# A change to a kernel

A Trainium2 kernel in Tile for eight cores. Each change is traced through the code before it is run; then its result is given, and at the end why.

## The inputs

From the reference program:

~~~python
kernel_name = 'mk_decoder_postln_d1_seqx_r4_b69df2'
~~~

The reference program's inputs, by name, type and shape, before any split over the cores:

~~~text
x: bfloat16 [4, 1024, 256]
ctx_1024: bfloat16 [4, 77, 256]
L0_attn_Wq: bfloat16 [256, 256]
L0_attn_bq: bfloat16 [256]
L0_attn_Wk: bfloat16 [256, 64]
L0_attn_bk: bfloat16 [64]
L0_attn_Wv: bfloat16 [256, 64]
L0_attn_bv: bfloat16 [64]
L0_attn_Wo: bfloat16 [256, 256]
L0_attn_bo: bfloat16 [256]
L0_xattn_Wq: bfloat16 [256, 256]
L0_xattn_bq: bfloat16 [256]
L0_xattn_Wk: bfloat16 [256, 256]
L0_xattn_bk: bfloat16 [256]
L0_xattn_Wv: bfloat16 [256, 256]
L0_xattn_bv: bfloat16 [256]
L0_xattn_Wo: bfloat16 [256, 256]
L0_xattn_bo: bfloat16 [256]
L0_ffn_w1: bfloat16 [1024, 256]
L0_ffn_b1: bfloat16 [1024]
L0_ffn_w2: bfloat16 [256, 1024]
L0_ffn_b2: bfloat16 [256]
~~~

## The kernel

This version passes the check below. Parts that the changes do not touch are left out, as marked.

~~~python
import numpy as np
from concourse import mybir, bass
from concourse.masks import make_identity
ALU = mybir.AluOpType
ACT = mybir.ActivationFunctionType
AX = mybir.AxisListType
BF = mybir.dt.bfloat16
F32 = mybir.dt.float32
F16 = mybir.dt.float16
PSUM = bass.MemoryType.PSUM
RG = [list(range(8))]
NK = 77
def input_shard_spec():
    return {
        "x": (("core_a", "core_b"), None, None),
        "ctx_1024": (("core_a", "core_b"), None, None),
    }
def _rope_table():
    inv = (1.0 / 10000.0 ** (np.arange(0, 16, 2, dtype=np.float32) / np.float32(16))).astype(np.float32)
    fr = np.arange(1024, dtype=np.float32)[:, None] * inv[None, :]
    c, s = np.cos(fr).T, np.sin(fr).T
    t = np.concatenate([c, -c, -s, s], 0)
    return np.tile(t, (4, 1)).astype(np.float16)
def _sel():
    d = np.zeros((128, 4, 128), np.float32)
    for g in range(4):
        for rep in range(8):
            for j in range(16):
                d[32 * g + j, g, rep * 16 + j] = 1
                d[32 * g + 16 + j, g, rep * 16 + j] = 1
    return d.reshape(128, 512)
def _selc():
    d = np.zeros((128, 64), np.float32)
    for i in range(128):
        if i % 32 < 16:
            d[i, 16 * (i // 32) + i % 32] = 1
            d[i + 16, 16 * (i // 32) + i % 32] = 1
    return d
def _nblk():
    d = np.zeros((128, 3, 24), np.float32)
    for k in range(3):
        for i in range(128):
            d[i, k, 8 * k + i // 16] = 1
    return d.reshape(128, 72)
def _headmask():
    m = np.zeros((128, 10, 16), np.float32)
    for r in range(16 * NK):
        m[r % 128, r // 128, r // NK] = 1
    return m.reshape(128, 160)
def kernel(tc, ins, outs):
# ... lines 51 to 56 left out
    A = lambda n: ins["L0_attn_" + n]
    X = lambda n: ins["L0_xattn_" + n]
    W = lambda n: ins["L0_ffn_" + n]
# ... lines 60 to 77 left out
    with tc.sbuf_pool(name="const", bufs=1) as cp, \
         tc.tile_pool(name="work", bufs=2) as wk, \
         tc.tile_pool(name="ps", bufs=2, space=PSUM) as ps:
        def T(shape, dt, name, tag=None):
            return cp.tile(shape, dt, name=name, tag=tag or name)
        def MP(shape, dt, name="m"):
            return ps.tile(shape, dt, name=name, tag="m", bufs=2)
        def SP(shape, dt, name="s"):
            return ps.tile(shape, dt, name=name, tag="s", bufs=2)
        V, S, P, PE = nc.vector, nc.scalar, nc.gpsimd, nc.tensor
# ... lines 88 to 104 left out
        b1_r = T([8, 128], BF, "b1_r")
        b2_r = T([1, 256], BF, "b2_r")
        nc.sync.dma_start(out=xs[:, 0:4, :], in_=xv[:, 0:4, :])
        nc.scalar.dma_start(out=tab[:], in_=tab_d[:])
# ... lines 109 to 133 left out
        nc.sync.dma_start(out=b1_r[:], in_=W("b1").rearrange("(t p) -> t p", p=128))
        nc.sync.dma_start(out=b2_r[:], in_=W("b2")[None, :])
        nc.scalar.preload_act_table_set("exp_and_others")
        tb = lambda n: tab[:, offs[n][0]:offs[n][1]]
# ... lines 138 to 140 left out
        hm = tb("hm").rearrange("p (a b) -> p a b", b=16)
        ones = T([1, 512], BF, "ones")
        V.memset(ones[:], 1.0)
        onesf = T([1, 128], F32, "onesf")
        V.memset(onesf[:], 1.0)
# ... lines 146 to 165 left out
        at = T([128, 2, 1280], BF, "at")
        engines = {mybir.EngineType.Activation, mybir.EngineType.PE}
        ms = tc.manual_schedule(engines=engines)
        ms.__enter__()
        dz = T([128, 512], BF, "dz")
        V.memset(dz[:], 0.0)
        dps = ps.tile([128, 512], F32, name="dps", tag="dps", bufs=1)
        def warm(n, k=1):
            for _ in range(k):
                PE.matmul(dps[:, 0:n], lhsT=dz[:, 0:128], rhs=dz[:, 0:n], start=True, stop=True)
        warm(512, 7)
        def permute(eng, dst, src, n):
            s = src.rearrange("p (h j two) -> p h j two", j=8, two=2)
            d = dst.rearrange("p (h a j) -> p h a j", a=4, j=8)
            for a, o in ((0, 0), (1, 1), (2, 1), (3, 0)):
                eng.tensor_copy(d[:, :, a, :], s[:, :, :, o])
# ... lines 182 to 205 left out
        for hf in range(2):
            tp = SP([128, 2, 1024], BF, "tp")
            for c in range(2):
                for b in range(4):
# ... lines 210 to 213 left out
        bcol_p = ps.tile([128, 8], F32, name="bcol_p", tag="o", bufs=1)
        PE.matmul(bcol_p[:, 0:1], lhsT=bkp[:], rhs=ones[0:1, 0:1], start=True, stop=True)
        for g in range(4):
            PE.matmul(bcol_p[:, 1 + g:2 + g], lhsT=bqp[:, 128 * g:128 * g + 128], rhs=ones[0:1, 0:1], start=True, stop=True)
        V.tensor_copy(bcol[:, 0:5], bcol_p[:, 0:5])
        for hf in range(2):
            kp = MP([128, 512], F32, "kp")
            for c in range(2):
                PE.matmul(kp[:], lhsT=wkp[:, c, :], rhs=xT[:, c, hf * 512:hf * 512 + 512], start=(c == 0), stop=(c == 1))
            V.scalar_tensor_tensor(kcs[:, hf * 512:hf * 512 + 512], kp[:], bcol[:, 0:1], rope[:, hf * 512:hf * 512 + 512], op0=ALU.add, op1=ALU.mult)
        qps = []
        for g2 in range(2):
            qp = SP([128, 2, 512], F32, "qp")
            qps.append(qp)
            for i in range(2):
                g = 2 * g2 + i
                for c in range(2):
                    PE.matmul(qp[:, i, :], lhsT=wqp[:, c, 128 * g:128 * g + 128], rhs=xT[:, c, par_q], start=(c == 0), stop=(c == 1))
            if g2 == 0:
                ksq_p = ps.tile([128, 512], F32, name="ksq_p", tag="o", bufs=1)
# ... lines 234 to 236 left out
        def q_rope(g):
            V.scalar_tensor_tensor(qcs[:, g, :], qps[g // 2][:, g % 2, :], bcol[:, 1 + g:2 + g], rope[:, par_q], op0=ALU.add, op1=ALU.mult)
        def q_split(g):
            for a_ in range(2):
                V.tensor_scalar(qz[:, g, a_, :], qcs[:, g, :], haf[:, a_:a_ + 1], None, op0=ALU.mult)
        def k_rep(g, hf):
            krp = MP([128, 512], F32, "krp")
            PE.matmul(krp[:], lhsT=sel[:, g, :], rhs=kcs[:, hf * 512:hf * 512 + 512], start=True, stop=True)
            S.copy(krep[:, g, hf * 512:hf * 512 + 512], krp[:])
        def q_square(g2):
            qsq_p = SP([128, 512], F32, "qsq_p")
            for i in range(2):
                PE.matmul(qsq_p[64 * i:64 * i + 64, :], lhsT=selc, rhs=qcs[:, 2 * g2 + i, :], start=True, stop=True, tile_position=(0, 64 * i))
            S.activation(sq[:, g2, :], qsq_p[:], ACT.Square)
# ... lines 251 to 263 left out
        nrm_p = ps.tile([24, 512], F32, name="nrm_p", tag="o", bufs=1)
# ... lines 265 to 268 left out
        k_rep(2, 1)
        vp = SP([128, 8, 64], F32, "vp")
        for j in range(8):
            for c in range(2):
# ... lines 273 to 288 left out
        cb = T([128, 1], F32, "cb")
        V.tensor_scalar(cb[:], cb_p[:], -70.0, 70.0, op0=ALU.min, op1=ALU.add)
        P.tensor_copy(w1n[0:1, 0, 0:1], cb[0:1, :])
        P.tensor_copy(w2n[0:1, 0, 0:1], cb[0:1, :])
# ... lines 293 to 311 left out
        for t in range(10):
            n = min(128, 1232 - 128 * t)
            hw.append(((128 * t) // NK, (128 * t + n - 1) // NK + 1))
        def const_row(wmat, col0, brow, dst):
            p = MP([1, 256], F32, "crp")
            for c in range(2):
                PE.matmul(p[:], lhsT=bvc[:, col0 + c:col0 + c + 1], rhs=wmat[:, c, :], start=(c == 0), stop=False)
            PE.matmul(p[:], lhsT=ones[0:1, 0:1], rhs=brow[:], start=False, stop=True)
            V.tensor_copy(dst[:], p[:])
        def transpose_w(name):
            tp = MP([128, 2, 256], BF, "tpw")
            for ci in range(2):
                for co in range(2):
                    PE.transpose(tp[:, ci, 128 * co:128 * co + 128], xw[name][:, co, 128 * ci:128 * ci + 128], ident)
            V.tensor_copy(wT[name][:], tp[:])
        def setup_x():
            ctp = MP([128, 2, NK + 1], BF, "ctp")
            for c in range(2):
                PE.transpose(ctp[:, c, 0:NK], ctx[:, 128 * c:128 * c + 128], ident[0:NK, 0:NK])
            V.tensor_copy(ctxT[:], ctp[:, :, 0:NK])
            for c in range(2):
                P.tensor_copy(crep[:, c], ctxT[:, c:c + 1, :].broadcast_to([128, 16, NK]))
            yield
            transpose_w("Wk")
            yield
            xbc_p = MP([128, 4], F32, "xbc_p")
            for c in range(2):
                PE.matmul(xbc_p[:, c:c + 1], lhsT=xb["bk"][:, 128 * c:128 * c + 128], rhs=ones[0:1, 0:1], start=True, stop=True)
                PE.matmul(xbc_p[:, 2 + c:3 + c], lhsT=xb["bq"][:, 128 * c:128 * c + 128], rhs=ones[0:1, 0:1], start=True, stop=True)
            V.tensor_copy(xbk[:], xbc_p[:, 0:2])
            V.tensor_copy(xbq[:], xbc_p[:, 2:4])
            kxp = MP([128, 2, NK], F32, "kxp")
            for co in range(2):
                for c in range(2):
                    PE.matmul(kxp[:, co, :], lhsT=wT["Wk"][:, c, 128 * co:128 * co + 128], rhs=ctxT[:, c, :], start=(c == 0), stop=(c == 1))
            for co in range(2):
                V.tensor_scalar(kx[:, co, :], kxp[:, co, :], xbk[:, co:co + 1], None, op0=ALU.add)
            yield
            transpose_w("Wv")
            for co in range(2):
                V.tensor_tensor(kblk[:, co, 8 * co:8 * co + 8, :], kx[:, co:co + 1, :].broadcast_to([128, 8, NK]),
                                bmt.unsqueeze(2).broadcast_to([128, 8, NK]), ALU.mult)
                yield
            for c in range(2):
                for hf in range(2):
                    for o0 in range(0, 616, 308):
                        ap_ = MP([128, 308], F32, "ap_")
                        o1 = hf * 616 + o0
                        PE.matmul(ap_[:], lhsT=xw["Wq"][:, hf, 128 * c:128 * c + 128], rhs=kbf[:, hf, o1:o1 + 308], start=True, stop=True)
                        V.tensor_copy(at[:, c, o1:o1 + 308], ap_[:])
                        yield
            for c in range(2):
                P.tensor_tensor(at2[:, c, :], at[:, c, 0:1232], at[:, c, 0:1232], ALU.mult)
            V.tensor_reduce(vmx[:], vaug[:].rearrange("p j g d -> p (j g d)"), axis=AX.X, op=ALU.max, apply_absolute_value=True)
            V.tensor_scalar(vmx[:], vmx[:], 1e-5, None, op0=ALU.mult)
            yield 4
            ebp = MP([128, 20], F32, "ebp")
            for t in range(10):
                n = min(128, 1232 - 128 * t)
                for hf in range(2):
                    PE.matmul(ebp[0:n, t:t + 1], lhsT=kbf[:, hf, 128 * t:128 * t + n], rhs=xbq[:, hf:hf + 1], start=(hf == 0), stop=(hf == 1))
                for c in range(2):
                    PE.matmul(ebp[0:n, 10 + t:11 + t], lhsT=at2[:, c, 128 * t:128 * t + n], rhs=onecb[:], start=(c == 0), stop=(c == 1))
            V.memset(eb[:], 0.0)
            nb = T([128, 2, 10], F32, "nb")
            V.memset(nb[:], 0.0)
            ev = ebp[:].rearrange("p (a b) -> p a b", a=2)
            V.tensor_copy(nb[:, :, 0:9], ev[:, :, 0:9])
            V.tensor_copy(nb[0:80, :, 9:10], ev[0:80, :, 9:10])
            nb2 = T([128, 2], F32, "nb2")
            V.tensor_reduce(nb2[:], nb[:], axis=AX.X, op=ALU.max, apply_absolute_value=True)
            yield 2
            nbt = MP([2, 128], F32, "nbt")
            PE.transpose(nbt[:], nb2[:], identf[:])
            nb3 = T([2, 1], F32, "nb3")
            V.tensor_reduce(nb3[:], nbt[:], axis=AX.X, op=ALU.max)
            nb4 = T([2, 2], F32, "nb4")
            V.tensor_scalar(nb4[:], identf[0:2, 0:2], nb3[:], None, op0=ALU.mult)
            yield 2
            nbb = MP([128, 2], F32, "nbb")
            PE.matmul(nbb[:], lhsT=ones2[:], rhs=nb4[:], start=True, stop=True)
            V.tensor_scalar(cx[:, 1:2], nbb[:, 0:1], -0.25, -30.0, op0=ALU.mult, op1=ALU.min)
            V.tensor_scalar(cx[:, 1:2], cx[:, 1:2], 30.0, None, op0=ALU.add)
            V.tensor_copy(nb2[:, 1:2], nbb[:, 1:2])
            P.tensor_tensor(nb2[:, 0:1], nb2[:, 1:2], halfc[:], ALU.pow)
            yield 2
            V.tensor_scalar(cx[:, 0:1], nb2[:, 0:1], -16.1 * 1.01 / 4, -40.0, op0=ALU.mult, op1=ALU.min)
            V.tensor_scalar(cx[:, 0:1], cx[:, 0:1], 40.0, None, op0=ALU.add)
            S.activation(eb[:, 0:9], nb[:, 0, 0:9], ACT.Exp, bias=cx[:, 1:2], scale=0.25)
            S.activation(eb[0:80, 9:10], nb[0:80, 0, 9:10], ACT.Exp, bias=cx[0:80, 1:2], scale=0.25)
            V.tensor_tensor(hme[:], hm, eb[:].unsqueeze(2).broadcast_to([128, 10, 16]), ALU.mult)
            V.tensor_copy(vblk[:, :, :, 16], hme[:])
            yield
            crf = crep[:].rearrange("p c h j -> p c (h j)")
            for t in range(10):
                n = min(128, 1232 - 128 * t)
                h0, h1 = hw[t]
                nh = h1 - h0
                vp_ = MP([128, 48], F32, "vp_")
                for c in range(2):
                    PE.matmul(vp_[0:n, 0:16 * nh], lhsT=crf[:, c, 128 * t:128 * t + n], rhs=wT["Wv"][:, c, 16 * h0:16 * h1], start=(c == 0), stop=(c == 1))
                V.tensor_tensor(vblk[0:n, t, h0:h1, 0:16], vp_[0:n, 0:16 * nh].rearrange("p (h d) -> p h d", d=16),
                                hme[0:n, t, h0:h1].unsqueeze(2).broadcast_to([n, nh, 16]), ALU.mult)
                if t % 2 == 1:
                    yield
        def setup_rows():
            bvc_p = MP([128, 4], F32, "bvc_p")
            for c in range(2):
                PE.matmul(bvc_p[:, c:c + 1], lhsT=bvr[:, 128 * c:128 * c + 128], rhs=ones[0:1, 0:1], start=True, stop=True)
                PE.matmul(bvc_p[:, 2 + c:3 + c], lhsT=xb["bv"][:, 128 * c:128 * c + 128], rhs=ones[0:1, 0:1], start=True, stop=True)
            V.tensor_copy(bvc[:], bvc_p[:])
            yield
            transpose_w("Wo")
            yield
            const_row(wo_n, 0, bo_r, crow)
            yield
            const_row(wT["Wo"], 2, xb["bo"], xcrow)
            yield
            crb = MP([128, 256], F32, "crb")
            PE.matmul(crb[:], lhsT=ones[0:1, 0:128], rhs=crow[:], start=True, stop=True)
            V.tensor_copy(crow_b[:], crb[:])
            yield
            for t in range(4):
                P.tensor_tensor(x_res[:, t, :], x_own[:, t, :], crow_b[:], ALU.add)
        wmx = T([128, 8], F32, "wmx")
        s1 = T([128, 2], F32, "s1")
        s2 = T([128, 2], F32, "s2")
        MAGIC = 1536.0
        def quant(eng, dst, src, inv, tmp):
            eng.tensor_scalar(tmp, src, inv, MAGIC, op0=ALU.mult, op1=ALU.add)
            eng.tensor_scalar(dst, tmp, MAGIC, None, op0=ALU.subtract)
        def global_scale(col, name, r):
            tp_ = MP([1, 128], F32, "gs_t")
            PE.transpose(tp_[:], col, identf[:])
            sc = T([1, 3], F32, name + "_sc")
            V.tensor_reduce(sc[:, 2:3], tp_[:], axis=AX.X, op=ALU.max)
            V.tensor_scalar(sc[:, 0:1], sc[:, 2:3], 1e-6, 1.0 / 127.0, op0=ALU.max, op1=ALU.mult)
            V.reciprocal(sc[:, 1:2], sc[:, 0:1])
            yield 3
            bp = MP([128, 2], F32, "gs_b")
            PE.matmul(bp[:], lhsT=onesf[:], rhs=sc[:, 0:2], start=True, stop=True)
            V.tensor_copy(r[:], bp[:])
            yield
        w1q = T([128, 8, 256], BF, "w1q", "xs")
        w2q = T([128, 2, 1024], BF, "w2q", "xT")
        w1T = T([128, 2, 1024], BF, "w1T")
        w2T = T([128, 8, 256], BF, "w2T")
        b1c = T([128, 8], F32, "b1c")
        def setup_ffn():
            for i, (src, dst, s) in enumerate(((w1n, w1q, s1), (w2n, w2q, s2))):
                sf = src[:].rearrange("p a b -> p (a b)")
                df = dst[:].rearrange("p a b -> p (a b)")
                for q in range(4):
                    V.tensor_reduce(wmx[:, q:q + 1], sf[:, 512 * q:512 * q + 512], axis=AX.X, op=ALU.max, apply_absolute_value=True)
                    yield
                wm = T([128, 1], F32, f"wm{i}")
                V.tensor_reduce(wm[:], wmx[:, 0:4], axis=AX.X, op=ALU.max)
                yield
                yield from global_scale(wm[:], f"gs{i}", s)
                for q in range(4):
                    tmp = wk.tile([128, 512], F16, name="wqt", tag="wqt")
                    quant(V, df[:, 512 * q:512 * q + 512], sf[:, 512 * q:512 * q + 512], s[:, 1:2], tmp[:])
                    yield
            for c in range(2):
                for h_ in range(2):
                    tp = MP([128, 512], BF, "tpf")
                    for b in range(4):
                        PE.transpose(tp[:, 128 * b:128 * b + 128], w1q[:, h_ * 4 + b, 128 * c:128 * c + 128], ident)
                    V.tensor_copy(w1T[:, c, h_ * 512:h_ * 512 + 512], tp[:])
                    yield
            for h_ in range(4):
                tp = MP([128, 2, 256], BF, "tpf2")
                for b in range(2):
                    for c in range(2):
                        PE.transpose(tp[:, b, 128 * c:128 * c + 128], w2q[:, c, 128 * (2 * h_ + b):128 * (2 * h_ + b) + 128], ident)
                V.tensor_copy(w2T[:, 2 * h_:2 * h_ + 2, :], tp[:])
                yield
            b1p = MP([128, 8], BF, "b1p")
            PE.transpose(b1p[:], b1_r[:], ident[0:8, 0:8])
            V.tensor_copy(b1c[:], b1p[:])
        def layer_norm(src, dst, tag):
            st = wk.tile([128, 6], F32, name="st", tag="st" + tag)
            mv = wk.tile([128, 2], F32, name="mv", tag="mv" + tag)
            V.bn_stats(st[:], src)
            V.bn_aggr(mv[:], st[:])
            ve = wk.tile([128, 2], F32, name="ve", tag="ve" + tag)
            V.tensor_scalar(ve[:, 0:1], mv[:, 1:2], 1e-5, None, op0=ALU.add)
            P.tensor_tensor(ve[:, 1:2], ve[:, 0:1], nhalf[:], ALU.pow)
            yield 2
            V.tensor_scalar(dst, src, mv[:, 0:1], ve[:, 1:2], op0=ALU.subtract, op1=ALU.mult)
        def transpose_tile(src, dst):
            tp = MP([128, 2, 128], BF, "ttp")
            for c in range(2):
                PE.transpose(tp[:, c, :], src[:, 128 * c:128 * c + 128], ident)
            V.tensor_copy(dst, tp[:])
        x_res = T([128, 4, 256], F32, "x_res")
        x1 = T([128, 4, 256], BF, "x1")
        x1T = T([128, 2, 512], BF, "x1T")
        x2 = T([128, 4, 256], BF, "x2")
        x2T = T([128, 2, 512], BF, "x2T")
        xmx = T([128, 4], F32, "xmx")
        osb = T([128, 4, 512], BF, "osb")
        rcs = T([128, 8, 16], F32, "rcs")
        def proj_ln(on, w, brow, res, dst, tag):
            oT = wk.tile([128, 2, 128], BF, name="oT", tag="oT" + tag)
            transpose_tile(on, oT[:])
            yield
            yp = MP([128, 256], F32, "yp")
            for c in range(2):
                PE.matmul(yp[:], lhsT=oT[:, c, :], rhs=w[:, c, :], start=(c == 0), stop=(c == 1 and brow is None))
            if brow is not None:
                PE.matmul(yp[:], lhsT=ones[0:1, 0:128], rhs=brow[:], start=False, stop=True)
            r = wk.tile([128, 256], F32, name="r", tag="r" + tag)
            V.tensor_tensor(r[:], yp[:], res, ALU.add)
            yield from layer_norm(r[:], dst, tag)
        def post_self(t):
            op_ = MP([128, 4, 128], BF, "op_")
            for g in range(4):
                PE.transpose(op_[:, g, :], osb[:, g, 128 * t:128 * t + 128], ident)
            ov = op_[:].rearrange("p g (h d) -> p (g h) d", d=32)
            sm = wk.tile([128, 16], F32, name="sm", tag="sm")
            V.tensor_scalar(sm[:], ov[:, :, 16], 1e-33, None, op0=ALU.max)
            V.reciprocal(rcs[:, t, :], sm[:])
            on = wk.tile([128, 256], BF, name="on", tag="on")
            V.tensor_tensor(on[:].rearrange("p (h d) -> p h d", d=16), ov[:, :, 0:16], rcs[:, t, :].unsqueeze(2).broadcast_to([128, 16, 16]), ALU.mult)
            yield 2
            yield from proj_ln(on, wo_n, None, x_res[:, t, :], x1[:, t, :], "a")
            yield
            transpose_tile(x1[:, t, :], x1T[:, :, 128 * t:128 * t + 128])
        flags = []
        def check_flag():
            fl = T([128, 2], F32, "fl")
            V.tensor_reduce(fl[:, 0:1], rcs[:].rearrange("p t h -> p (t h)"), axis=AX.X, op=ALU.max)
            V.tensor_scalar(fl[:, 0:1], fl[:, 0:1], 1e-31, vmx[:], op0=ALU.mult, op1=ALU.max)
            V.tensor_scalar(fl[:, 1:2], fl[:, 0:1], 1.0, None, op0=ALU.is_gt)
            fl_p = MP([1, 1], F32, "fl_p")
            PE.matmul(fl_p[:], lhsT=fl[:, 1:2], rhs=onec[:], start=True, stop=True)
            fli = T([1, 1], mybir.dt.int32, "fli")
            V.tensor_copy(fli[:], fl_p[:])
            flags.append(nc.values_load(fli[0:1, 0:1], min_val=0, max_val=128))
        pxs = {}
        def post_cross(t):
            px = pxs[t]
            op_ = SP([128, 16, 17], F32, "xo")
            PE.matmul(op_[:], lhsT=px[:, 0, :], rhs=vblk[:, 0].rearrange("p h d -> p (h d)"), start=True, stop=False, skip_group_check=True)
            for u in range(1, 10):
                h0, h1 = hw[u]
                n = min(128, 1232 - 128 * u)
                PE.matmul(op_[:, h0:h1, :], lhsT=px[0:n, u, :], rhs=vblk[0:n, u, h0:h1, :], start=False, stop=(u == 9), skip_group_check=True)
            rc = rcs[:, 4 + t, :]
            sm = wk.tile([128, 16], F32, name="sm2", tag="sm2")
            V.tensor_scalar(sm[:], op_[:, :, 16], 1e-33, None, op0=ALU.max)
            V.reciprocal(rc, sm[:])
            on = wk.tile([128, 256], BF, name="on2", tag="on2")
            V.tensor_tensor(on[:].rearrange("p (h d) -> p h d", d=16), op_[:, :, 0:16], rc.unsqueeze(2).broadcast_to([128, 16, 16]), ALU.mult)
            yield 2
            if t == 3:
                check_flag()
            yield from proj_ln(on, wT["Wo"], xcrow, x1[:, t, :], x2[:, t, :], "b")
            V.tensor_reduce(xmx[:, t:t + 1], x2[:, t, :], axis=AX.X, op=ALU.max, apply_absolute_value=True)
            yield
            transpose_tile(x2[:, t, :], x2T[:, :, 128 * t:128 * t + 128])
        active = []
        named = {}
        turn = [0]
        def start(name, gen):
            named[name] = [gen, turn[0] + 1]
            active.append(named[name])
        def running(name):
            return name in named and named[name] in active
        def drain(name):
            if running(name):
                for _ in named[name][0]:
                    pass
                active.remove(named[name])
        def step(limit):
            turn[0] += 1
            for ent in [e for e in active if e[1] <= turn[0]][:limit]:
                active.remove(ent)
                try:
                    ent[1] = turn[0] + (next(ent[0]) or 1)
                    active.append(ent)
                except StopIteration:
                    pass
        class Unit:
            need = ()
            def S(self): pass
            def E(self): pass
            def L(self): pass
        def attn_units(t0, nt, bank_js):
            qa, qb = 128 * t0, 128 * (t0 + nt)
            res = []
            for g in range(4):
                st = {}
                for bi, js in enumerate(bank_js):
                    bank = []
                    for j in js:
                        s = max(qa, 128 * (j // 2) + 64 * (j % 2))
                        bank.append((j, s, qb - s))
                    ncol = sum(n for _, _, n in bank)
                    pts = [None, None]
                    for hp in range(2):
                        u = Unit()
                        d = {}
                        def fS(g=g, hp=hp, bank=bank, d=d):
                            sp = d["sp"] = SP([128, 2, 512], F32, "st")
                            off = 0
                            for (j, s, n) in bank:
                                for h in range(2):
                                    PE.matmul(sp[:, h, off:off + n], lhsT=krep[64 * h:64 * h + 64, g, 128 * j:128 * j + 128],
                                              rhs=qz[64 * h:64 * h + 64, g, hp, s:s + n], start=True, stop=True, tile_position=(64 * h, 0))
                                off += n
                        def fE(hp=hp, bank=bank, d=d, ncol=ncol, pts=pts):
                            pt = wk.tile([128, 2, 512], BF, name="pt", tag="pt", bufs=6)
                            S.activation(pt[:, :, 0:ncol], d["sp"][:, :, 0:ncol], ACT.Exp, bias=cb[:], scale=0.25)
                            off = 0
                            for (j, s, n) in bank:
                                if s == 128 * (j // 2) + 64 * (j % 2):
                                    V.tensor_tensor(pt[:, :, off:off + 64], pt[:, :, off:off + 64],
                                                    mask[:].unsqueeze(1).broadcast_to([128, 2, 64]), ALU.mult)
                                off += n
                            pts[hp] = pt
                        def fL(g=g, bi=bi, bank=bank, pts=pts, st=st):
                            if bi == 0:
                                st["o"] = ps.tile([128, 128 * nt], F32, name="o", tag="o", bufs=1)
                            op_ = st["o"]
                            off = 0
                            for k, (j, s, n) in enumerate(bank):
# ... lines 640 to 650 left out
                        u.S, u.E = fS, fE
                        u.L = fL if hp == 1 else (lambda: None)
                        res.append(u)
            return res
        def cross_units(t):
            res = []
            for u0 in (0, 4, 8):
# ... lines 658 to 660 left out
                def fS(u0=u0, un=un, d=d):
                    if u0 == 0:
                        for nm in ("setup_x", "setup_rows", f"post{t}"):
                            drain(nm)
                        pxs[t] = wk.tile([128, 10, 128], BF, name="pxs", tag="pxs")
                    sp = d["sp"] = SP([128, 4, 128], F32, "sx")
                    for k in range(un):
                        for c in range(2):
                            PE.matmul(sp[:, k, :], lhsT=at[:, c, 128 * (u0 + k):128 * (u0 + k) + 128], rhs=x1T[:, c, 128 * t:128 * t + 128], start=(c == 0), stop=(c == 1))
                def fE(u0=u0, un=un, d=d):
                    S.activation(pxs[t][:, u0:u0 + un, :], d["sp"][:, 0:un, :], ACT.Exp, bias=cx[:, 0:1], scale=0.25)
                def fL(u0=u0):
                    if u0 == 8:
                        start(f"pc{t}", post_cross(t))
                u.S, u.E, u.L = fS, fE, fL
                res.append(u)
            return res
        def mix(a, b, at0, every):
            res = []
            b = list(b)
            for i, u in enumerate(a):
                res.append(u)
                if i >= at0 and (i - at0) % every == 0 and b:
                    res.append(b.pop(0))
            return res + b
        c0 = attn_units(0, 2, [[0, 3], [1, 2]])
# ... lines 687 to 691 left out
        LAG = 2
        units[0].S()
        for i in range(len(units) + LAG):
            if i == 8:
                start("setup_ffn", setup_ffn())
            if i + 1 < len(units):
                units[i + 1].S()
            if i < len(units):
                units[i].E()
            if i >= LAG:
                units[i - LAG].L()
            step(2)
            warm(256)
        while running("post3"):
            step(4)
        for u in cross_units(3):
            u.S()
            u.E()
            u.L()
        while active:
            step(4)
        ms.__exit__(None, None, None)
        flag = flags[0]
        with tc.If(flag > 0):
            flat = lambda ap: ap.rearrange("p a d -> p (a d)")
            vx_p = MP([NK, 256], F32, "vx_p")
            for c in range(2):
                PE.matmul(vx_p[:], lhsT=ctxT[:, c, :], rhs=wT["Wv"][:, c, :], start=(c == 0), stop=(c == 1))
            vx = T([NK, 256], BF, "vx")
            V.tensor_copy(vx[:], vx_p[:])
            kbr = T([1, 1232], BF, "kbr")
            for p4 in range(4):
                kb_p = MP([1, 308], F32, "kb_p")
                for hf in range(2):
                    PE.matmul(kb_p[:], lhsT=xbq[:, hf:hf + 1], rhs=kbf[:, hf, 308 * p4:308 * p4 + 308], start=(hf == 0), stop=(hf == 1))
                V.tensor_copy(kbr[:, 308 * p4:308 * p4 + 308], kb_p[:])
            with tc.For_i(0, 4) as t:
                t128 = t * 128
                mneg = wk.tile([128, 1024], BF, name="mneg", tag="mneg", bufs=1)
                nc.sync.dma_start(out=mneg[:], in_=band_d[:, bass.ds(1024 - t * 256 - par, 1024)])
                onf = T([128, 256], BF, "onf")
                qst = T([128, 128], BF, "qst")
                kst = T([128, 1024], BF, "kst")
                vst = T([128, 8, 32], BF, "vst")
                with tc.For_i(0, 4) as g:
                    V.tensor_copy(qst[:], flat(qcs[:, bass.ds(g, 1), bass.ds(t128, 128)]))
                    V.tensor_copy(kst[:], flat(krep[:, bass.ds(g, 1), :]))
                    V.tensor_copy(vst[:], vaug[:, :, bass.ds(g, 1), :].rearrange("p j a d -> p j (a d)"))
                    for h in range(4):
                        r0 = 32 * h
                        s_ = SP([128, 1024], F32, "s_f")
                        for hf in range(2):
                            PE.matmul(s_[:, 512 * hf:512 * hf + 512], lhsT=qst[r0:r0 + 32, :],
                                      rhs=kst[r0:r0 + 32, 512 * hf:512 * hf + 512], start=True, stop=True, tile_position=(r0, 0))
                        sm_ = wk.tile([128, 1024], F32, name="sm_f", tag="sm_f", bufs=1)
                        V.tensor_tensor(sm_[:], s_[:], mneg[:], ALU.add)
                        nm = wk.tile([128, 2], F32, name="nm_f", tag="nm_f")
                        V.tensor_reduce(nm[:, 0:1], sm_[:], axis=AX.X, op=ALU.max)
                        V.tensor_scalar(nm[:, 1:2], nm[:, 0:1], -0.25, None, op0=ALU.mult)
                        pe_ = wk.tile([128, 8, 128], BF, name="pe_f", tag="pe_f", bufs=1)
                        S.activation(pe_[:].rearrange("p a b -> p (a b)"), sm_[:], ACT.Exp, bias=nm[:, 1:2], scale=0.25)
                        tp = MP([128, 8, 128], BF, "tp_f")
                        for b in range(8):
                            PE.transpose(tp[:, b, :], pe_[:, b, :], ident)
                        pT = wk.tile([128, 8, 128], BF, name="pT_f", tag="pT_f", bufs=1)
                        V.tensor_copy(pT[:], tp[:])
                        of = MP([128, 32], F32, "of")
                        for b in range(8):
                            PE.matmul(of[:], lhsT=pT[:, b, :], rhs=vst[:, b, :], start=(b == 0), stop=(b == 7))
                        rcf = wk.tile([128, 1], F32, name="rc_f", tag="rc_f")
                        V.reciprocal(rcf[:], of[:, 16:17])
                        V.tensor_scalar(onf[:, bass.ds(g * 64 + 16 * h, 16)], of[:, 0:16], rcf[:], None, op0=ALU.mult)
                x1d = flat(x1[:, bass.ds(t, 1), :])
                for _ in proj_ln(onf, wo_n, None, flat(x_res[:, bass.ds(t, 1), :]), x1d, "a"):
                    pass
                transpose_tile(x1d, x1T[:, :, bass.ds(t128, 128)])
                onx = T([128, 256], BF, "onx")
                for p4 in range(4):
                    sx_ = MP([128, 4, NK], F32, "sx_f")
                    sxf = flat(sx_[:])
                    for c in range(2):
                        PE.matmul(sxf, lhsT=x1T[:, c, bass.ds(t128, 128)], rhs=at[:, c, 308 * p4:308 * p4 + 308], start=(c == 0), stop=False)
                    PE.matmul(sxf, lhsT=ones[0:1, 0:128], rhs=kbr[:, 308 * p4:308 * p4 + 308], start=False, stop=True)
                    mx = wk.tile([128, 3, 4], F32, name="mx_f", tag="mx_f")
                    V.tensor_reduce(mx[:, 0, :], sx_[:], axis=AX.X, op=ALU.max)
                    sd = wk.tile([128, 4, NK], F32, name="sd_f", tag="sd_f")
                    V.tensor_tensor(sd[:], sx_[:], mx[:, 0, :].unsqueeze(2).broadcast_to([128, 4, NK]), ALU.subtract)
                    pxf = wk.tile([128, 4, NK], F32, name="px_f", tag="px_f")
                    S.activation(flat(pxf[:]), flat(sd[:]), ACT.Exp, scale=0.25)
                    V.tensor_reduce(mx[:, 1, :], pxf[:], axis=AX.X, op=ALU.add)
                    V.reciprocal(mx[:, 2, :], mx[:, 1, :])
                    pn = wk.tile([128, 4, NK], BF, name="pn_f", tag="pn_f")
                    V.tensor_tensor(pn[:], pxf[:], mx[:, 2, :].unsqueeze(2).broadcast_to([128, 4, NK]), ALU.mult)
                    tpx = MP([NK, 4, 128], BF, "tpx_f")
                    for i in range(4):
                        PE.transpose(tpx[:, i, :], pn[:, i, :], ident)
                    pTx = wk.tile([NK, 4, 128], BF, name="pTx_f", tag="pTx_f")
                    V.tensor_copy(pTx[:], tpx[:])
                    ox = MP([128, 64], F32, "ox_f")
                    for i in range(4):
                        PE.matmul(ox[:, 16 * i:16 * i + 16], lhsT=pTx[:, i, :], rhs=vx[:, 64 * p4 + 16 * i:64 * p4 + 16 * i + 16], start=True, stop=True)
                    V.tensor_copy(onx[:, 64 * p4:64 * p4 + 64], ox[:])
                x2d = flat(x2[:, bass.ds(t, 1), :])
                for _ in proj_ln(onx, wT["Wo"], xcrow, x1d, x2d, "b"):
                    pass
                V.tensor_reduce(xmx[:, bass.ds(t, 1)], x2d, axis=AX.X, op=ALU.max, apply_absolute_value=True)
                transpose_tile(x2d, x2T[:, :, bass.ds(t128, 128)])
        xl = T([128, 1], F32, "xl")
        V.tensor_reduce(xl[:], xmx[:], axis=AX.X, op=ALU.max)
        x8 = T([128, 8], F32, "x8")
        h8 = T([128, 8], F32, "h8")
        hl = T([128, 1], F32, "hl")
        magic = T([128, 1], F32, "magic")
        P.memset(magic[:], MAGIC)
        every = [T([128, 8, 256], BF, f"every{t}") for t in range(4)]
        def shared_scale(parts, r, w0, w1, w2):
            m = wk.tile([128, 1], F32, name="gm", tag="gm")
            V.tensor_reduce(m[:], parts, axis=AX.X, op=ALU.max)
            warm(512, w0)
            tp_ = MP([1, 128], F32, "gs_t")
            PE.transpose(tp_[:], m[:], identf[:])
            warm(512, w1)
            mx = wk.tile([1, 1], F32, name="gmx", tag="gmx")
            V.tensor_reduce(mx[:], tp_[:], axis=AX.X, op=ALU.max)
            bp = MP([128, 1], F32, "gs_b")
            PE.matmul(bp[:], lhsT=onesf[:], rhs=mx[:], start=True, stop=True)
            warm(512, w2)
            V.tensor_scalar(r[:, 0:1], bp[:], 1e-6, 1.0 / 127.0, op0=ALU.max, op1=ALU.mult)
            V.reciprocal(r[:, 1:2], r[:, 0:1])
        with tc.collective(replica_groups=RG, shared_outs=[x8[:], h8[:]] + [e[:] for e in every], sems=6) as cc, \
             tc.manual_schedule(engines={mybir.EngineType.PE, mybir.EngineType.Activation}):
            inc = cc.remote_dma_broadcast_einops(x8[:], xl[:], remote_sem=cc.sems[0], repeat="R p f -> S p (R f)")
            cc.wait_inc(cc.sems[0], inc, acquire=[x8[:]])
            sx = T([128, 2], F32, "sx")
            shared_scale(x8[:], sx, 3, 1, 2)
            xq = T([128, 2, 512], BF, "xq")
            xqt = T([128, 1024], F16, "xqt")
            quant(V, xq[:].rearrange("p c n -> p (c n)"), x2T[:].rearrange("p c n -> p (c n)"), sx[:, 1:2], xqt[:])
            ss = T([128, 1], F32, "ss")
            V.tensor_tensor(ss[:], sx[:, 0:1], s1[:, 0:1], ALU.mult)
            b1s = T([128, 8], F32, "b1s")
            V.tensor_scalar(b1s[:], b1c[:], ss[:, 0:1], None, op0=ALU.mult)
            hh = T([128, 8, 512], BF, "hh", "qz")
            hm8 = T([128, 8], F32, "hm8")
            for ht in range(8):
                fp = (SP if ht % 4 < 2 else MP)([128, 512], F32, "fp")
                for c in range(2):
                    PE.matmul(fp[:], lhsT=w1T[:, c, 128 * ht:128 * ht + 128], rhs=xq[:, c, :], start=(c == 0), stop=(c == 1))
                S.activation(hh[:, ht, :], fp[:], ACT.Gelu, bias=b1s[:, ht:ht + 1], scale=ss[:, 0:1])
                V.tensor_reduce(hm8[:, ht:ht + 1], hh[:, ht, :], axis=AX.X, op=ALU.max, apply_absolute_value=True)
            for ht in range(3, 8):
                PE.matmul(dps[:], lhsT=dz[:, 0:128], rhs=hh[:, ht, :], start=True, stop=True)
                warm(512)
            V.tensor_reduce(hl[:], hm8[:], axis=AX.X, op=ALU.max)
            inc = cc.remote_dma_broadcast_einops(h8[:], hl[:], remote_sem=cc.sems[1], repeat="R p f -> S p (R f)")
            cc.wait_inc(cc.sems[1], inc, acquire=[h8[:]])
            sh = T([128, 2], F32, "sh")
            shared_scale(h8[:], sh, 2, 1, 3)
            hq = T([128, 8, 512], BF, "hq", "krep")
            hqt = []
            for t in range(4):
                q = T([128, 8, 128], F16, f"hqt{t}", ("w1n", "w2n", "qcs", "osb")[t])
                hqt.append(q)
                src = hh[:, :, 128 * t:128 * t + 128]
                if t == 0:
                    V.tensor_scalar(q[:], src, sh[:, 1:2], MAGIC, op0=ALU.mult, op1=ALU.add)
                elif t == 2:
                    P.tensor_scalar(q[:], src, sh[:, 1:2], MAGIC, op0=ALU.mult, op1=ALU.add)
                else:
                    S.activation(q[:], src, ACT.Identity, bias=magic[:], scale=sh[:, 1:2])
            so = T([128, 1], F32, "so")
            for t in range(4):
                V.tensor_scalar(hq[:, :, 128 * t:128 * t + 128], hqt[t][:], MAGIC, None, op0=ALU.subtract)
                if t == 0:
                    V.tensor_tensor(so[:], sh[:, 0:1], s2[:, 0:1], ALU.mult)
                fp2 = MP([128, 256], F32, "fp2")
                for ht in range(8):
                    PE.matmul(fp2[:], lhsT=hq[:, ht, 128 * t:128 * t + 128], rhs=w2T[:, ht, :], start=(ht == 0), stop=False)
                PE.matmul(fp2[:], lhsT=ones[0:1, 0:128], rhs=b2_r[:], start=False, stop=True)
                r = wk.tile([128, 256], F32, name="r3", tag="r3")
                V.scalar_tensor_tensor(r[:], fp2[:], so[:, 0:1], x2[:, t, :], op0=ALU.mult, op1=ALU.add)
                st = wk.tile([128, 6], F32, name="st3", tag="st3")
                mv = wk.tile([128, 2], F32, name="mv3", tag="mv3")
                ve = wk.tile([128, 4], F32, name="ve3", tag="ve3")
                V.bn_stats(st[:], r[:])
                V.bn_aggr(mv[:], st[:])
                V.tensor_scalar(ve[:, 0:1], mv[:, 1:2], 1e-5, None, op0=ALU.add)
                V.tensor_scalar(ve[:, 2:3], mv[:, 0:1], -1.0, None, op0=ALU.mult)
                P.tensor_tensor(ve[:, 1:2], ve[:, 0:1], nhalf[:], ALU.pow)
                ot = wk.tile([128, 256], BF, name="ot", tag="ot", bufs=4)
                if t == 3:
                    V.tensor_scalar(ot[:], r[:], mv[:, 0:1], ve[:, 1:2], op0=ALU.subtract, op1=ALU.mult)
                else:
                    P.tensor_tensor(ve[:, 3:4], ve[:, 2:3], ve[:, 1:2], ALU.mult)
                    S.activation(ot[:], r[:], ACT.Identity, bias=ve[:, 3:4], scale=ve[:, 1:2])
                inc = cc.remote_dma_broadcast_einops(every[t][:], ot[:], remote_sem=cc.sems[2 + t], repeat="R p f -> S p R f")
                cc.wait_inc(cc.sems[2 + t], inc, acquire=[every[t][:]])
        ov = out.rearrange("b (t r two) d -> t r b (two d)", two=2, r=128)
        for t in range(4):
            (nc.sync if t % 2 == 0 else nc.scalar).dma_start(out=ov[t], in_=every[t][:].rearrange("p (b two) d -> p b (two d)", two=2))
~~~

## The check

Each version is built for the chip and then run in the instruction-level simulator with its race detector on. The run must end, and the outputs must be finite and agree with the reference within bounds. A version can fail by a data race, a semaphore race, a deadlock, NaN or inf, wrong values, a read of memory that it has not written, or a refusal by the build. The simulator fills memory that was never written with NaN and refuses most reads of bytes that still belong to an earlier tile. Tile gives a tile its slot at its first write; tiles of one tag take their slots in the order in which the code first writes them, while other ready work may be reordered; a deadlock over slots is found when the kernel is built.

## Change 1, to the kernel above

~~~diff
--- before.py
+++ after.py
@@ -457,6 +457,7 @@
         w1T = T([128, 2, 1024], BF, "w1T")
         w2T = T([128, 8, 256], BF, "w2T")
         b1c = T([128, 8], F32, "b1c")
+        b2b = T([128, 256], F32, "b2b")
         def setup_ffn():
             for i, (src, dst, s) in enumerate(((w1n, w1q, s1), (w2n, w2q, s2))):
                 sf = src[:].rearrange("p a b -> p (a b)")
@@ -489,6 +490,9 @@
             b1p = MP([128, 8], BF, "b1p")
             PE.transpose(b1p[:], b1_r[:], ident[0:8, 0:8])
             V.tensor_copy(b1c[:], b1p[:])
+            b2p = MP([128, 256], F32, "b2p")
+            PE.matmul(b2p[:], lhsT=ones[0:1, 0:128], rhs=b2_r[:], start=True, stop=True)
+            V.tensor_copy(b2b[:], b2p[:])
         def layer_norm(src, dst, tag):
             st = wk.tile([128, 6], F32, name="st", tag="st" + tag)
             mv = wk.tile([128, 2], F32, name="mv", tag="mv" + tag)
@@ -819,7 +823,7 @@
             V.tensor_scalar(r[:, 0:1], bp[:], 1e-6, 1.0 / 127.0, op0=ALU.max, op1=ALU.mult)
             V.reciprocal(r[:, 1:2], r[:, 0:1])
         with tc.collective(replica_groups=RG, shared_outs=[x8[:], h8[:]] + [e[:] for e in every], sems=6) as cc, \
-             tc.manual_schedule(engines={mybir.EngineType.PE, mybir.EngineType.Activation}):
+             tc.manual_schedule(engines={mybir.EngineType.PE, mybir.EngineType.Activation, mybir.EngineType.DVE}):
             inc = cc.remote_dma_broadcast_einops(x8[:], xl[:], remote_sem=cc.sems[0], repeat="R p f -> S p (R f)")
             cc.wait_inc(cc.sems[0], inc, acquire=[x8[:]])
             sx = T([128, 2], F32, "sx")
@@ -846,7 +850,7 @@
             inc = cc.remote_dma_broadcast_einops(h8[:], hl[:], remote_sem=cc.sems[1], repeat="R p f -> S p (R f)")
             cc.wait_inc(cc.sems[1], inc, acquire=[h8[:]])
             sh = T([128, 2], F32, "sh")
-            shared_scale(h8[:], sh, 2, 1, 3)
+            shared_scale(h8[:], sh, 4, 2, 5)
             hq = T([128, 8, 512], BF, "hq", "krep")
             hqt = []
             for t in range(4):
@@ -860,19 +864,22 @@
                 else:
                     S.activation(q[:], src, ACT.Identity, bias=magic[:], scale=sh[:, 1:2])
             so = T([128, 1], F32, "so")
+            V.tensor_tensor(so[:], sh[:, 0:1], s2[:, 0:1], ALU.mult)
+            for t in range(4):
+                P.scalar_tensor_tensor(x_res[:, t, :], b2b[:], so[:, 0:1], x2[:, t, :], op0=ALU.mult, op1=ALU.add)
+            fp2s = []
             for t in range(4):
                 V.tensor_scalar(hq[:, :, 128 * t:128 * t + 128], hqt[t][:], MAGIC, None, op0=ALU.subtract)
-                if t == 0:
-                    V.tensor_tensor(so[:], sh[:, 0:1], s2[:, 0:1], ALU.mult)
-                fp2 = MP([128, 256], F32, "fp2")
+                fp2 = (MP if t % 2 else SP)([128, 256], F32, "fp2")
+                fp2s.append(fp2)
                 for ht in range(8):
-                    PE.matmul(fp2[:], lhsT=hq[:, ht, 128 * t:128 * t + 128], rhs=w2T[:, ht, :], start=(ht == 0), stop=False)
-                PE.matmul(fp2[:], lhsT=ones[0:1, 0:128], rhs=b2_r[:], start=False, stop=True)
-                r = wk.tile([128, 256], F32, name="r3", tag="r3")
-                V.scalar_tensor_tensor(r[:], fp2[:], so[:, 0:1], x2[:, t, :], op0=ALU.mult, op1=ALU.add)
-                st = wk.tile([128, 6], F32, name="st3", tag="st3")
-                mv = wk.tile([128, 2], F32, name="mv3", tag="mv3")
-                ve = wk.tile([128, 4], F32, name="ve3", tag="ve3")
+                    PE.matmul(fp2[:], lhsT=hq[:, ht, 128 * t:128 * t + 128], rhs=w2T[:, ht, :], start=(ht == 0), stop=(ht == 7))
+            for t in range(4):
+                r = wk.tile([128, 256], F32, name="r3", tag="r3", bufs=4)
+                V.scalar_tensor_tensor(r[:], fp2s[t][:], so[:, 0:1], x_res[:, t, :], op0=ALU.mult, op1=ALU.add)
+                st = wk.tile([128, 6], F32, name="st3", tag="st3", bufs=4)
+                mv = wk.tile([128, 2], F32, name="mv3", tag="mv3", bufs=4)
+                ve = wk.tile([128, 4], F32, name="ve3", tag="ve3", bufs=4)
                 V.bn_stats(st[:], r[:])
                 V.bn_aggr(mv[:], st[:])
                 V.tensor_scalar(ve[:, 0:1], mv[:, 1:2], 1e-5, None, op0=ALU.add)
~~~

### Trace

1. The diff, hunk by hunk.
 - Hunk 1 adds `b2b`, a const tile [128, 256] F32: 1,024 bytes per partition, own tag.
 - Hunk 2, at the tail of `setup_ffn`: a new tag "m" tile `b2p` (1 KiB, one bank), one PE matmul from `ones` and `b2_r`, one DVE copy into `b2b`.
 - Hunk 3 puts DVE among the engines kept in written order in the collective region.
 - Hunk 4 changes the second `shared_scale` warm counts from 2, 1, 3 to 4, 2, 5 (writes to `dps`).
 - Hunk 5 moves `so` ahead of the loop and adds four Pool `scalar_tensor_tensor` writes to `x_res`. It splits the final loop in two, alternates `fp2` over tags "s" and "m", drops the b2 matmul with `stop` moved to `ht == 7`, and sets `bufs=4` on "r3", "st3", "mv3" and "ve3".

2. Is `b2b` written before its first read? The matmul contracts over one partition: `ones[0:1, 0:128]` is [1, 128] and `b2_r` is [1, 256], so the output is [128, 256], every row b2. `ones` is set by `V.memset(ones[:], 1.0)` and `b2_r` by `nc.sync.dma_start(out=b2_r[:]...`. The code follows the last yield of the generator, so it runs in the final `next`, which `while active: step(4)` forces before `ms.__exit__`. `V.tensor_copy(b2b[:], b2p[:])` covers all 256 columns. The Pool reads come later, and Tile orders them on this write.

3. Can `b2p` jam tag "m"? PE order is the `b1p` transpose, then the `b2p` matmul. With two slots, `b2p` takes the one used before `b1p`, whose consumer does not depend on `b2p`. `b1p` is read by the DVE copy into `b1c`. No accumulation is left open in either: `start=True, stop=True`. This cannot close a cycle.

4. PSUM total: tag "s" is sized by `SP([128, 2, 1024], BF)`, 4 KiB, so two slots take 4 banks. Tag "m" has 2 KiB tiles, 2 banks; "dps" and "o" take one each. That is 8, and the change adds no tag.

5. Four `fp2` tiles are now live together. Is there a slot for each? t = 0 uses SP, t = 1 MP, t = 2 SP, t = 3 MP: two of each, against two slots of each. The earlier holders of "s" are `fp` for ht = 4 and 5, read by the Gelu activations. For "m" the last are `gs_t` and `gs_b` of the second `shared_scale`, read by `V.tensor_reduce(mx[:]...` and by the `tensor_scalar` into `r[:, 0:1]`; both precede the `hq` writes in DVE order. No further SP or MP tile follows, so nothing waits for the late releases.

6. Banks and flags: each `fp2` lies in its own slot, so PE writing t = 1 while DVE reads t = 0 touches another bank. The chain runs `start` at ht = 0 and `stop` at ht = 7, eight matmuls. The Trainium skill's PSUM page says a `first_mm` matmul clears the bits over its bank and the rest accumulate; no two groups share a bank.

7. Does fixed DVE order create a wait cycle? The order after `sh` is: `hqt[0]`; `so`; `hq` t = 0, 1, 2, 3; then the four tails.
 - `hq` t = 1 and t = 3 wait for ACT, whose Identity operations need only `hh`, `sh` and `magic`.
 - `hq` t = 2 waits for Pool's `hqt[2]`, which likewise needs no later DVE result.
 - PE's t = 0 matmuls need `hq` t = 0 only.
 - Tail t = 0 needs `fp2s[0]` and `x_res`. Pool's `x_res` writes need `so`, `b2b` and `x2`, all earlier.
 - At t = 3, the DVE `ot` write waits for the Pool power, fed by the DVE `ve[:, 0:1]` before it.
 Every edge points backwards in written order, so no cycle appears.

8. The earlier part under the same ordering: `hm8[ht]` follows Gelu ht, and Gelu ht waits for PE ht, never for a reduce. `quant` follows `sx`, and `b1s` follows `ss`. The engine that carries `cc.wait_inc` is not printed. If it were DVE, the wait for `every[t]` needs each core's `ot` t, which is issued before that wait in written order. ACT supplies `ot` 0 to 2 from earlier DVE and Pool results, so it closes either way.

9. Is reusing `x_res` safe? Its readers are `proj_ln` in `post_self` and in the `tc.If` block, both before the collective region. Tile tracks the write-after-read on this same tile. Trips t = 0 to 3 write columns 0:256 of each row block, and tail t reads the same block. `x2[:, t, :]` is only read, after any rewrite in the If.

10. Are the Pool operands legal? `b2b` F32, `so` [128, 1] F32, `x2` BF and `x_res` F32 are all in SBUF; none is in PSUM, which Pool cannot reach. `P.tensor_tensor` and `P.tensor_scalar` with a pointer scalar are already used in the code. The skill does not say whether Pool takes the fused `scalar_tensor_tensor` form; this stays a refusal risk, not a finding.

11. Values: before, the tail formed (acc + b2)·so + x2. Now it forms acc·so + (b2·so + x2). These are equal apart from fp32 rounding. `so` is `sh` times `s2`, complete before Pool reads it.

12. Work tiles: with `bufs=4` and four trips, no slot of "r3" or its companions is reused. Growth is 2 KiB for "r3", 1 KiB for `b2b` and small padded slots; the SBUF total cannot be formed from what is printed. The extra warms write `dps` on one in-order engine and nobody reads it.

13. Weighing: no race, cycle or unwritten read was found. The riskiest new access is Pool's write of `x_res` from `b2b`, closed by `V.tensor_copy(b2b[:], b2p[:])` and Tile's tracking. The four live `fp2` tiles close on the two-and-two slot count. The remaining doubt is a build refusal of the Pool operation. The forecast is a pass.

Verdict before the run: it passes the check (chance of passing: 80 in 100).

### Result

The version was refused by the build.

~~~text
ValueError: I-2485: Engine Pool is invalid for TensorScalarPtr instruction. Must be DVE. A scalar_tensor_tensor runs only on the Vector engine (DVE), and the compiler refuses the program. Use nc.vector.scalar_tensor_tensor
~~~

## Trying a fix

Step 10 left this refusal open. `P.scalar_tensor_tensor` into `x_res` is the TensorScalarPtr instruction named in I-2485, invalid on engine Pool. The printed Pool forms `tensor_scalar` and `tensor_tensor` can scale `b2b` once and add each `x2` block, keeping the work on Pool.

~~~diff
--- before.py
+++ after.py
@@ -866,6 +866,7 @@
             so = T([128, 1], F32, "so")
             V.tensor_tensor(so[:], sh[:, 0:1], s2[:, 0:1], ALU.mult)
+            P.tensor_scalar(b2b[:], b2b[:], so[:, 0:1], None, op0=ALU.mult)
             for t in range(4):
-                P.scalar_tensor_tensor(x_res[:, t, :], b2b[:], so[:, 0:1], x2[:, t, :], op0=ALU.mult, op1=ALU.add)
+                P.tensor_tensor(x_res[:, t, :], b2b[:], x2[:, t, :], ALU.add)
             fp2s = []
             for t in range(4):
~~~

Both replacement forms run on Pool elsewhere in the code, and `b2b` has no other reader, so scaling it in place changes nothing else. Each `x_res` block still becomes b2·so + x2. Tile orders the adds after the scaling. No tile is added. The risks left are the SBUF total, which cannot be formed here, and a second fault under the fixed DVE order; both look small. Chance of passing: 86 in 100.

The patched version passed the check.

The pass confirms that the build takes `b2b` scaled in place and added on Pool, and that no second fault was hidden; it was not run on a chip. The patch cures the fault for the check and keeps the work on Pool, giving up only the fused form: five instructions for four. The forecast's "Both replacement forms run on Pool elsewhere" is loose: the printed Pool `tensor_scalar` carries two operations, this one a single multiply. No other printed place needs mending.

## Why change 1 failed

The deciding rule comes from the message: "A scalar_tensor_tensor runs only on the Vector engine (DVE)". It turns on the pairing of engine and instruction, so shapes, dtypes, slots and ordering play no part. Before the change the final `r` was formed by `V.scalar_tensor_tensor`, and b2 entered through a PE matmul, so Pool had no part in that sum.

On a chip. The build refuses this version, so no program exists and nothing reaches a chip.

The trace in hindsight. Step 10 reached the deciding line and let it go as a refusal risk, with the Pool uses of `tensor_tensor` and `tensor_scalar` as comfort. Those are different instructions, so they do not vouch for the fused one. Every other printed `scalar_tensor_tensor` is issued by `V`: the `kcs` and `qcs` writes and the final `r` write. The added line was thus the only printed use of that form on Pool. That is a pointer, not proof, but it deserved more weight than a forecast of 80 in 100 for a pass gave it.

Step 12 left the SBUF total open; the patched version adds no tile and was built, so the total fits. Step 8 supposes that some engine carries `cc.wait_inc`. As called here it executes nothing and holds no engine, and this core's later accesses to the acquired buffer wait for the count. Its finding of no cycle does not suffer from this. The first run stopped at the build, and its message says nothing of the slot and cycle findings of steps 5 and 7; the pass of the patched version, which keeps those lines, agrees with them.

To carry over. When a change moves a fused operation to another engine, check that this exact instruction, not a simpler relative, is allowed there: `scalar_tensor_tensor` is accepted only on the Vector engine, while Pool takes the separate `tensor_scalar` multiply and `tensor_tensor` add used here.
